# A change to a kernel

A Trainium2 kernel in raw Bass. Each change is traced through the code before it is run; then its result is given, and at the end why.

## The inputs

From the reference program:

~~~python
kernel_name = 'mk_adj_resnorm_d2_adj_r2_9dc927'
~~~

The reference program's inputs, by name, type and shape:

~~~text
x: float32 [4096, 128]
adj: float32 [4096, 4096]
L0_gnn_gat_W: float32 [3, 128, 128]
L0_gnn_gat_a: float32 [3, 256, 1]
L0_gnn_edge_Wih: float32 [384, 128]
L0_gnn_edge_Whh: float32 [384, 128]
L0_gnn_edge_bih: float32 [384]
L0_gnn_edge_bhh: float32 [384]
L0_gnn_node_Wih: float32 [384, 128]
L0_gnn_node_Whh: float32 [384, 128]
L0_gnn_node_bih: float32 [384]
L0_gnn_node_bhh: float32 [384]
L1_gnn_W: float32 [128, 128]
~~~

## The kernel

This version passes the check below. Parts that the changes do not touch are left out, as marked.

~~~python
from contextlib import ExitStack
import numpy as np
import concourse.bass as bass
from concourse import mybir
from concourse.alu_op_type import AluOpType as ALU
F32 = mybir.dt.float32
BF16 = mybir.dt.bfloat16
I32 = mybir.dt.int32
ACT = mybir.ActivationFunctionType
AX_X = mybir.AxisListType.X
P = 128
N = 4096
H = 128
HEADS = 3
TILES = N // P
CHUNK = 512
CHUNKS = N // CHUNK
ROWS = CHUNK // P
GROUP = 4
GROUPS = TILES // GROUP
QUARTERS = 4
QUARTER = N // QUARTERS
SPLITS = 3
SCORES = 2 * HEADS
PARTS = 1 + SPLITS * SCORES
NEG, POS, NEG_DIAG, POS_DIAG = 0, 32, 64, 96
BIG = 1e30
ALPHA = 0.2
EPS = 1e-5
def memory(nc, stack):
    def sbuf(name, shape, dtype=F32):
        return stack.enter_context(nc.sbuf_tensor(name, shape, dtype))
    def psum(name, shape, dtype=F32):
        return stack.enter_context(nc.psum_tensor(name, shape, dtype))
    def semaphore(name):
        return stack.enter_context(nc.semaphore(name))
    return sbuf, psum, semaphore
def wait(engine, semaphore, count):
    if not isinstance(count, int) or count > 0:
        engine.wait_ge(semaphore, count)
# ... lines 41 to 44 left out
def score_phase(nc, io, dram):
    with ExitStack() as stack:
        sbuf, psum, semaphore = memory(nc, stack)
        RING = 4
        x_rows = sbuf("p0_x_rows", [P, TILES, H])
# ... lines 50 to 59 left out
        adj_t = sbuf("p0_adj_t", [P, RING, ROWS, GROUP, P])
# ... lines 61 to 66 left out
        scores = sbuf("p0_scores", [SCORES, 2, CHUNK])
        most = sbuf("p0_most", [1, CHUNK])
        flag = sbuf("p0_flag", [1, 1], I32)
# ... lines 70 to 75 left out
        in_x = semaphore("p0_in_x")
# ... lines 77 to 101 left out
        def _(sync):
# ... lines 103 to 107 left out
            def load_chunk(c):
                for g in range(GROUPS):
                    slot = g % RING
                    wait(sync, group_done, GROUPS * c + g - RING + 1)
                    wait(sync, masks_ready, GROUPS * c + g - RING + 1)
# ... lines 113 to 120 left out
            sync.dma_start(dram["flag"], flag[:]).then_inc(out_flag, 16)
            sync.wait_ge(out_flag, 16)
        @block.scalar
        def _(act):
            for half in range(2):
                act.dma_start(diag[:, half], io["diag_row"][:, half * CHUNK:(half + 1) * CHUNK]
                              .broadcast_to([P, CHUNK])).then_inc(in_diag[half], 16)
# ... lines 128 to 133 left out
            def chunk_pair(i, last):
                for half in range(2):
# ... lines 136 to 145 left out
                    if not last:
                        act.dma_start(diag[:, half], io["diag_row"][:, bass.ds((c + 2) * CHUNK, CHUNK)]
                                      .broadcast_to([P, CHUNK])).then_inc(in_diag[half], 16)
# ... lines 149 to 156 left out
        def _(dve):
# ... lines 158 to 178 left out
            nc.vector.tensor_copy(flag[:], most[:, 0:1]).then_inc(u_ready, 1)
            def chunk_pair(i):
                for half in range(2):
                    c = 2 * i + half
                    for g in range(GROUPS):
                        slot = g % RING
                        n = GROUPS * c + g
                        dve.wait_ge(in_adj[slot], 16 * (GROUPS // RING * c + g // RING + 1))
# ... lines 187 to 197 left out
                    dve.wait_ge(group_done, GROUPS * (c + 1))
# ... lines 199 to 205 left out
                    nc.vector.tensor_tensor(diag_x[:], diag[:, half], x_cols[:, bass.ds(c * CHUNK, CHUNK)],
                                            ALU.mult).then_inc(diag_x_ready, 1)
# ... lines 208 to 213 left out
                    nc.vector.scalar_tensor_tensor(scores[:, half], raw[:, half], ALPHA, raw[:, half],
                                                   ALU.mult, ALU.min).then_inc(scores_ready, 1)
            dve.wait_ge(in_x, 32)
# ... lines 217 to 220 left out
            nc.vector.tensor_reduce(flag[:], most[:], AX_X, ALU.max).then_inc(flag_ready, 1)
        @block.tensor
        def _(pe):
# ... lines 224 to 228 left out
            pe.wait_ge(in_x, 32)
# ... lines 230 to 239 left out
            def chunk_pair(i):
                for half in range(2):
# ... lines 242 to 244 left out
                    for g in range(GROUPS):
                        slot = g % RING
                        pe.wait_ge(in_adj[slot], 16 * (GROUPS // RING * c + g // RING + 1))
                        pe.wait_ge(masks_ready, GROUPS * c + g + 1)
                        for k in range(GROUP):
                            t = g * GROUP + k
                            first, final = t == 0, t == TILES - 1
                            nc.tensor.matmul(ps_sums[half][:], x_rows[:, t, :], adj_t[:, slot, :, k, :],
# ... lines 253 to 261 left out
                                     start=True, stop=True).then_inc(scores_summed, 1)
            chunk_pair(0)
            with pe.Fori(1, CHUNKS // 2) as i:
                chunk_pair(i)
def attention_phase(nc, io, dram):
    with ExitStack() as stack:
        sbuf, psum, semaphore = memory(nc, stack)
# ... lines 269 to 284 stand in the diff
        row_parts = sbuf("p1_row_parts", [P, QUARTERS, TILES])
        gathered = sbuf("p1_gathered", [H, HEADS, P])
        by_head = sbuf("p1_by_head", [P, HEADS, H])
# ... lines 288 to 297 stand in the diff
        rows_summed = semaphore("p1_rows_summed")
        quarter_masked = semaphore("p1_quarter_masked")
        absent_ready = semaphore("p1_absent_ready")
        masked = semaphore("p1_masked")
        att_ready = semaphore("p1_att_ready")
        turned = semaphore("p1_turned")
        weighted_ready = semaphore("p1_weighted_ready")
        gathered_part = semaphore("p1_gathered_part")
        gathered_ready = semaphore("p1_gathered_ready")
        inverse_step = semaphore("p1_inverse_step")
        inverse_ready = semaphore("p1_inverse_ready")
        head_summed = semaphore("p1_head_summed")
        by_head_ready = semaphore("p1_by_head_ready")
        pair_ready = semaphore("p1_pair_ready")
        support_ready = semaphore("p1_support_ready")
        support_turned = semaphore("p1_support_turned")
        support_copied = semaphore("p1_support_copied")
        out_support = [semaphore(f"p1_out_support{i}") for i in range(2)]
        out_rows = semaphore("p1_out_rows")
        passed = semaphore("p1_passed")
# ... lines 318 to 325 stand in the diff
                sync.dma_start(stage[:, q], io["adj"][bass.ds(t * P, P), q * QUARTER:(q + 1) * QUARTER]) \
                    .then_inc(in_stage[q], 16)
            def load_turned(t, g):
                slot = g % RING
                wait(sync, weighted_ready, GROUPS * t + g - RING + 1)
                sync.dma_start(
                    adj_t[:, slot],
                    io["adj_t"][bass.ds(t, 1), :, g * GROUP:(g + 1) * GROUP, :]
                    .rearrange("j p c r -> p (j c) r")).then_inc(in_adj[slot], 16)
            def load(t, ahead):
                for g in range(GROUPS):
# ... lines 337 to 359 stand in the diff
                wait(pool, masked, QUARTERS * HEADS * (t - 1))
                for q in range(QUARTERS):
                    wait_apart(pool, in_stage[q], 16 * (t + 1), passed)
                    nc.gpsimd.tensor_scalar(absent[:, slot, q * QUARTER:(q + 1) * QUARTER], stage[:, q],
                                            0.0, BIG, ALU.is_le, ALU.mult).then_inc(quarter_masked, 1)
                pool.wait_ge(quarter_masked, QUARTERS * (t + 1))
                own = absent[:, slot, bass.ds(t * P, P)]
                nc.gpsimd.tensor_tensor(own, own, big_diag[:], ALU.add).then_inc(absent_ready, 1)
            def add_heads(t):
                pool.wait_ge(by_head_ready, t + 1)
                nc.gpsimd.tensor_tensor(pair_sum[:], by_head[:, 0], by_head[:, 1], ALU.add) \
                  .then_inc(pair_ready, 1)
                pool.wait_ge(pair_ready, t + 1)
                wait(pool, support_turned, t)
                nc.gpsimd.tensor_tensor(support[:], pair_sum[:], by_head[:, 2], ALU.add) \
                  .then_inc(support_ready, 1)
            def pair(i, first, last):
                for slot in range(2):
                    t = 2 * i + slot
                    if not last:
# ... lines 380 to 392 stand in the diff
                act.wait_ge(in_stage[q], 16 * (t + 1))
                wait(act, rows_summed, QUARTERS * t + q)
                nc.scalar.activation(spare[:], stage[:, q], ACT.Copy,
                                     accum_out=row_parts[:, q, bass.ds(t, 1)]).then_inc(rows_summed, 1)
            def exponentiate(t, slot, h):
                act.wait_ge(masked, QUARTERS * HEADS * t + QUARTERS * (h + 1))
                if h == 0:
                    wait(act, inverse_ready, t - 1)
# ... lines 401 to 408 stand in the diff
                act.wait_ge(inverse_ready, t + 1)
                wait(act, support_ready, t + 1)
                for h in range(HEADS):
                    last = nc.scalar.activation(by_head[:, h], ps_support[:, h * P:(h + 1) * P], ACT.Copy,
                                                scale=inverse[:, slot, 1, h:h + 1])
                last.then_inc(by_head_ready, 1)
            def store_support(t, slot, i):
                act.wait_ge(support_turned, t + 1)
                wait(act, out_support[slot], 16 * i)
                nc.scalar.copy(support_t[:, slot], ps_support[:, HEADS * P:(HEADS + 1) * P]) \
                  .then_inc(support_copied, 1)
                act.wait_ge(support_copied, t + 1)
                act.dma_start(dram["support"][:, bass.ds(t * P, P)], support_t[:, slot]) \
                   .then_inc(out_support[slot], 16)
            def pair(i, first, last):
                for slot in range(2):
                    t = 2 * i + slot
                    before, attend = not (first and slot == 0), not (last and slot)
                    if before:
                        scale_heads(t - 1, 1 - slot)
                    for h in range(HEADS):
                        if attend:
                            exponentiate(t + 1, 1 - slot, h)
                        if h < HEADS - 1 and not last:
                            sum_rows(t + 2, 2 * h)
# ... lines 434 to 455 stand in the diff
                h, q = divmod(k, QUARTERS)
                if k == 0:
                    dve.wait_ge(absent_ready, t + 1)
                    wait(dve, att_ready, HEADS * (t - 1))
                if h == 0:
                    wait_apart(dve, turned, GROUPS * (t - 2) + GROUPS // QUARTERS * (q + 1), passed)
                if q:
                    wait_apart(dve, masked, QUARTERS * HEADS * t + k, passed)
                cut = slice(q * QUARTER, (q + 1) * QUARTER)
                nc.vector.tensor_tensor_reduce(
                    out=att[:, slot, h, cut], in0=absent[:, slot, cut], in1=neg_e[:, h, cut],
                    scale=1.0, scalar=least[:, slot, h, q - 1:q] if q else 3e38,
                    op0=ALU.add, op1=ALU.min, accum_out=least[:, slot, h, q:q + 1]).then_inc(masked, 1)
            def weigh(t, g):
                n = GROUPS * t + g
                slot = g % RING
                dve.wait_ge(turned, n + 1)
                dve.wait_ge(in_adj[slot], 16 * (GROUPS // RING * t + g // RING + 1))
                wait(dve, gathered_part, n - 1)
                tile = adj_t[:, slot]
# ... lines 476 to 488 stand in the diff
                for slot in range(2):
                    t = 2 * i + slot
                    for g in range(GROUPS):
                        weigh(t, g)
                        if g == 0:
                            invert(t, slot)
                        for k in range(AHEAD + PER_TILE * g // GROUPS, AHEAD + PER_TILE * (g + 1) // GROUPS):
                            if k < PER_TILE and not (last and slot):
# ... lines 497 to 513 stand in the diff
                    pe.wait_ge(att_ready, HEADS * (t + 1))
                wait(pe, weighted_ready, n - 1)
                for k in range(GROUP):
                    c = g * GROUP + k
                    for h in range(HEADS):
                        last = nc.tensor.transpose(ps_att[g % 2][:, k, h, :],
                                                   att[:, slot, h, c * P:(c + 1) * P], identity[:])
                last.then_inc(turned, 1)
            def gather(t, g):
                pe.wait_ge(weighted_ready, GROUPS * t + g + 1)
                if g == 0:
                    wait(pe, gathered_ready, t)
                for k in range(GROUP):
                    c = g * GROUP + k
                    last = nc.tensor.matmul(ps_gathered[:, 0:HEADS * P], x_rows[:, c, :],
                                            weighted[:, g % 2, k].rearrange("p h r -> p (h r)"),
                                            start=c == 0, stop=c == TILES - 1)
                last.then_inc(gathered_part, 1)
            def project(t):
                pe.wait_ge(gathered_ready, t + 1)
                wait(pe, support_copied, t)
                for h in range(HEADS):
                    last = nc.tensor.matmul(ps_support[:, h * P:(h + 1) * P], gathered[:, h, :], w[:, h, :],
                                            start=True, stop=True)
                last.then_inc(head_summed, 1)
            def turn_support(t):
# ... lines 540 to 545 stand in the diff
                    for g in range(GROUPS):
                        if g < GROUPS - 1:
                            turn(t, slot, g + 1)
                        elif not (last and slot):
                            turn(t + 1, 1 - slot, 0)
                        gather(t, g)
                        if not (first and slot == 0):
                            if g == 0:
# ... lines 554 to 567 stand in the diff
        GATES = 3
        CELLS = 2
        w_in = sbuf("p2_w_in", [H, CELLS, GATES, H])
        w_state = sbuf("p2_w_state", [H, CELLS, GATES, H])
        bias_in = sbuf("p2_bias_in", [H, CELLS, GATES])
        bias_state = sbuf("p2_bias_state", [H, CELLS, GATES])
        bias_sum = sbuf("p2_bias_sum", [H, CELLS, GATES])
        bias_half = sbuf("p2_bias_half", [H, CELLS, GATES])
        bias_state_half = sbuf("p2_bias_state_half", [H, CELLS, GATES])
        identity = sbuf("p2_identity", [P, P])
# ... lines 578 to 580 left out
        x_rows = sbuf("p2_x_rows", [P, TILES, H])
        reset = sbuf("p2_reset", [H, CHUNK])
        update = sbuf("p2_update", [H, CHUNK])
# ... lines 584 to 594 left out
        row_parts = sbuf("p2_row_parts", [P, QUARTERS, TILES])
# ... lines 596 to 600 left out
        in_const = semaphore("p2_in_const")
# ... lines 602 to 619 left out
        inverse_ready = semaphore("p2_inverse_ready")
# ... lines 621 to 626 left out
        def _(sync):
            for c, cell in enumerate(("edge", "node")):
                sync.dma_start(w_in[:, c], io[f"{cell}_w_in"]).then_inc(in_const, 16)
                sync.dma_start(w_state[:, c], io[f"{cell}_w_state"]).then_inc(in_const, 16)
                sync.dma_start(bias_in[:, c], io[f"{cell}_bias_in"]).then_inc(in_const, 16)
                sync.dma_start(bias_state[:, c], io[f"{cell}_bias_state"]).then_inc(in_const, 16)
            sync.dma_start(identity[:], io["identity"]).then_inc(in_const, 16)
            sync.dma_start(diag[:], io["diag_cols"]).then_inc(in_const, 16)
            sync.dma_start(row_parts[:], dram["row_parts"]).then_inc(in_const, 16)
            sync.dma_start(x_rows[:], io["x"].rearrange("(t p) h -> p t h", p=P)).then_inc(in_const, 16)
            def pair(i):
                for half in range(2):
                    c = 2 * i + half
                    wait(sync, cell_ready, 2 * (c - 1))
                    wait(sync, gates_summed, 2 * (c - 1))
                    wait(sync, change_ready, 2 * (c - 1))
                    at = bass.ds(c * CHUNK, CHUNK)
                    sync.dma_start(support[:, half, 0], dram["sums"][:, at]).then_inc(in_chunk[half], 16)
                    sync.dma_start(support[:, half, 1], dram["support"][:, at]).then_inc(in_chunk[half], 16)
                    sync.dma_start(state[:, half], io["x_cols"][:, at]).then_inc(in_chunk[half], 16)
# ... lines 647 to 650 left out
            sync.dma_start(dram["x1"], mixed[:]).then_inc(out_x, 16)
            sync.wait_ge(scaled_x, TILES)
            sync.dma_start(dram["x1_scaled"], x_rows[:]).then_inc(out_x, 16)
            sync.wait_ge(out_x, 32)
        @block.gpsimd
        def _(pool):
# ... lines 657 to 661 left out
            def pair(i):
                for half in range(2):
                    for k in range(CELLS):
                        cell(CELLS * (2 * i + half) + k, half)
                    c = 2 * i + half
                    pool.wait_ge(cell_ready, CELLS * (c + 1))
                    wait(pool, both_turned, c)
                    nc.gpsimd.tensor_tensor(both[:], cell_out[:, 0], cell_out[:, 1], ALU.add) \
                      .then_inc(both_ready, 1)
# ... lines 671 to 678 left out
        def _(act):
            act.wait_ge(bias_ready, 1)
            def cell(n, k):
# ... lines 682 to 686 left out
                nc.scalar.activation(half_state[:], ps[3][:], ACT.Identity,
                                     bias=bias_state_half[:, k, 2:3], scale=0.5)
# ... lines 689 to 703 left out
            act.wait_ge(inverse_ready, 1)
# ... lines 705 to 709 left out
        def _(dve):
            dve.wait_ge(in_const, 16 * 12)
            nc.vector.tensor_tensor(bias_sum[:], bias_in[:], bias_state[:], ALU.add).then_inc(bias_step, 1)
            nc.vector.tensor_scalar(bias_state_half[:], bias_state[:], 0.5, None, ALU.mult)
            dve.wait_ge(bias_step, 1)
            nc.vector.tensor_scalar(bias_half[:], bias_sum[:], 0.5, None, ALU.mult).then_inc(bias_ready, 1)
            def cell(c, n, k):
# ... lines 717 to 722 left out
                nc.vector.tensor_tensor(pre[:], ps[2][:], gated[:], ALU.add).then_inc(pre_ready, 1)
# ... lines 724 to 730 left out
            def chunk(c):
# ... lines 732 to 734 left out
                turned = gates[0][0][:].rearrange("p (j h) -> p j h", j=ROWS)
                for j in range(ROWS):
                    last = nc.vector.scalar_tensor_tensor(
# ... lines 738 to 773 left out
        def _(pe):
# ... lines 775 to 786 left out
            def turn(c):
                pe.wait_ge(both_ready, c + 1)
                for j in range(ROWS):
                    last = nc.tensor.transpose(gates[0][0][:, j * P:(j + 1) * P], both[:, j * P:(j + 1) * P],
                                               identity[:])
                last.then_inc(both_turned, 1)
            def pair(i):
                for half in range(2):
                    c = 2 * i + half
                    wait(pe, mixed_ready, c)
                    pe.wait_ge(in_chunk[half], 48 * (i + 1))
                    for k in range(CELLS):
                        cell(CELLS * c + k, k, half)
                    turn(c)
# ... lines 801 to 803 left out
def propagate_phase(nc, io, dram, out):
    with ExitStack() as stack:
        sbuf, psum, semaphore = memory(nc, stack)
        RING = 4
        x1 = sbuf("p3_x1", [P, TILES, H])
        scaled = sbuf("p3_scaled", [P, TILES, H])
        own = sbuf("p3_own", [P, ROWS, H])
        identity = sbuf("p3_identity", [P, P])
        w1 = sbuf("p3_w1", [H, H])
        adj_t = sbuf("p3_adj_t", [P, RING, ROWS, GROUP, P])
# ... lines 814 to 822 left out
        ps_gathered = [psum(f"p3_ps_gathered{i}", [P, CHUNK]) for i in range(2)]
        ps_out = [psum(f"p3_ps_out{i}", [P, ROWS, H]) for i in range(2)]
        in_const = semaphore("p3_in_const")
# ... lines 826 to 829 left out
        gathered_ready = semaphore("p3_gathered_ready")
# ... lines 831 to 837 left out
        inverse_ready = semaphore("p3_inverse_ready")
# ... lines 839 to 843 left out
        def _(sync):
            sync.dma_start(scaled[:], dram["x1_scaled"]).then_inc(in_const, 16)
            def load_chunk(c):
                for g in range(GROUPS):
# ... lines 848 to 853 left out
                    if isinstance(c, int) and g == 0:
                        sync.dma_start(identity[:], io["identity"]).then_inc(in_const, 16)
                        sync.dma_start(w1[:], io["w1_t"]).then_inc(in_const, 16)
                        sync.dma_start(x1[:], dram["x1"]).then_inc(in_const, 16)
# ... lines 858 to 861 left out
        def _(pool):
            pool.wait_ge(in_const, 64)
            def chunk(c):
                wait(pool, chunk_done, c)
                nc.gpsimd.tensor_copy(own[:], scaled[:, bass.ds(c * ROWS, ROWS), :]).then_inc(own_ready, 1)
# ... lines 867 to 870 left out
        def _(act):
            def chunk(c, half):
                act.wait_ge(chunk_done, c + 1)
                wait(act, out_summed, c)
                nc.scalar.copy(gathered[:], ps_gathered[half][:]).then_inc(gathered_ready, 1)
                act.wait_ge(out_summed, c + 1)
                wait(act, mixed_ready, c)
                for j in range(ROWS):
                    last = nc.scalar.activation(relu[:, j], ps_out[half][:, j], ACT.Relu,
                                                scale=dram["d_inverse"][:, bass.ds(c * ROWS + j, 1)])
# ... lines 881 to 886 left out
            def pair(i):
                for half in range(2):
                    chunk(2 * i + half, half)
# ... lines 890 to 895 left out
        def _(dve):
            dve.wait_ge(in_const, 64)
            def chunk(c, i, half):
# ... lines 899 to 914 left out
                nc.vector.reciprocal(inverse[:], root[:]).then_inc(inverse_ready, 1)
                dve.wait_ge(inverse_ready, c + 1)
# ... lines 917 to 921 left out
            def pair(i):
                for half in range(2):
                    chunk(2 * i + half, i, half)
# ... lines 925 to 928 left out
        def _(pe):
            pe.wait_ge(in_const, 64)
            def chunk(c, half):
                wait(pe, gathered_ready, c - 1)
                for g in range(GROUPS):
                    slot = g % RING
                    pe.wait_ge(in_adj[slot], 16 * (GROUPS // RING * c + g // RING + 1))
# ... lines 936 to 945 left out
                pe.wait_ge(gathered_ready, c + 1)
# ... lines 947 to 951 left out
            def pair(i):
                for half in range(2):
                    chunk(2 * i + half, half)
# ... lines 955 to 957 left out
def two_layers(nc, io, out):
    dram = {
        "scores": nc.dram_tensor("neg_scores", [SCORES, N], F32).ap(),
        "sums": nc.dram_tensor("neighbour_sums", [H, N], F32).ap(),
        "support": nc.dram_tensor("edge_support", [H, N], F32).ap(),
        "row_parts": nc.dram_tensor("row_parts", [P, QUARTERS, TILES], F32).ap(),
        "flag": nc.dram_tensor("negative_flag", [1, 1], I32).ap(),
        "x1": nc.dram_tensor("x1", [P, TILES, H], F32).ap(),
        "x1_scaled": nc.dram_tensor("x1_scaled", [P, TILES, H], F32).ap(),
    }
    with nc.sbuf_tensor("d_inverse", [P, TILES], F32) as d_inverse:
        dram["d_inverse"] = d_inverse
        score_phase(nc, io, dram)
        attention_phase(nc, io, dram)
        update_phase(nc, io, dram)
        propagate_phase(nc, io, dram, out)
def score_selection():
    select = np.zeros((P, SCORES), np.float32)
    for h in range(HEADS):
        for score, positive_half in ((h, 0), (HEADS + h, 1)):
# ... lines 978 to 983 left out
def kernel(x, adj, L0_gnn_gat_W, L0_gnn_gat_a, L0_gnn_edge_Wih, L0_gnn_edge_Whh, L0_gnn_edge_bih,
# ... lines 985 to 987 left out
    x, adj = np.asarray(x), np.asarray(adj)
    gat_w, gat_a = np.asarray(L0_gnn_gat_W), np.asarray(L0_gnn_gat_a)
    diag = np.diagonal(adj)
    def gate_rows(w):
        return np.asarray(w).reshape(3, H, H).transpose(2, 0, 1)
    def gate_bias(b):
        return np.asarray(b).reshape(3, H).T
    arrays = {
        "x": x,
        "x_cols": x.T,
        "adj": adj,
        "adj_t": adj.reshape(TILES, P, TILES, P).transpose(0, 3, 2, 1),
        "diag_row": diag.reshape(1, N),
# ... lines 1001 to 1003 left out
        "a": gat_a.reshape(HEADS, 2, H).transpose(2, 0, 1).reshape(H, SCORES),
        "edge_w_in": gate_rows(L0_gnn_edge_Wih),
        "edge_w_state": gate_rows(L0_gnn_edge_Whh),
        "edge_bias_in": gate_bias(L0_gnn_edge_bih),
        "edge_bias_state": gate_bias(L0_gnn_edge_bhh),
        "node_w_in": gate_rows(L0_gnn_node_Wih),
        "node_w_state": gate_rows(L0_gnn_node_Whh),
        "node_bias_in": gate_bias(L0_gnn_node_bih),
# ... lines 1012 to 1017 stand in the diff
    nc = bacc.Bacc("TRN2", target_bir_lowering=False, num_devices=1, dynamic_dma_scratch_size=1024)
    io = {name: nc.dram_tensor(f"in_{name}", a.shape, mybir.dt.from_np(a.dtype), kind="ExternalInput").ap()
          for name, a in arrays.items()}
    out = nc.dram_tensor("out", (N, H), F32, kind="ExternalOutput").ap()
    two_layers(nc, io, out)
    ran = run_bass_kernel_spmd(nc, [{f"in_{name}": a for name, a in arrays.items()}], core_ids=[0])
    return ran.results[0]["out"]
~~~

## The check

Each version is built for the chip and then run in the instruction-level simulator with its race detector on. The run must end, and the outputs must be finite and agree with the reference within bounds. A version can fail by a data race, a semaphore race, a deadlock, NaN or inf, wrong values, a read of memory that it has not written, or a refusal by the build. The simulator fills memory that was never written with NaN and refuses most reads of bytes that still belong to an earlier tile.

## Change 1, to the kernel above

~~~diff
--- before.py
+++ after.py
@@ -269,16 +269,10 @@
         STAGES = QUARTERS
         RING = 4
         x_rows = sbuf("p1_x_rows", [P, TILES, H])
-        neg_e = sbuf("p1_neg_e", [P, HEADS, N])
         identity = sbuf("p1_identity", [P, P])
+        flag = sbuf("p1_flag", [1, 1], I32)
         big_diag = sbuf("p1_big_diag", [P, P], BF16)
         w = sbuf("p1_w", [H, HEADS, H])
-        stage = sbuf("p1_stage", [P, STAGES, QUARTER])
-        spare = sbuf("p1_spare", [P, QUARTER], BF16)
-        absent = sbuf("p1_absent", [P, 2, N], BF16)
-        att = sbuf("p1_att", [P, 2, HEADS, N])
-        adj_t = sbuf("p1_adj_t", [P, RING, GROUP, P])
-        weighted = sbuf("p1_weighted", [P, 2, GROUP, HEADS, P])
         least = sbuf("p1_least", [P, 2, HEADS, QUARTERS])
         total = sbuf("p1_total", [P, 2, HEADS])
         inverse = sbuf("p1_inverse", [P, 2, 2, HEADS])
@@ -288,10 +282,32 @@
         pair_sum = sbuf("p1_pair_sum", [P, H])
         support = sbuf("p1_support", [P, H])
         support_t = sbuf("p1_support_t", [H, 2, P])
+        with ExitStack() as plain:
+            place, _, _ = memory(nc, plain)
+            any_rows = place("p1_any_rows", [P, N])
+            any_adj_t = place("p1_any_adj_t", [P, TILES, P])
+            any_neg_e = place("p1_any_neg_e", [P, 2, N])
+            any_att = place("p1_any_att", [P, 2, N])
+            any_weighted = place("p1_any_weighted", [P, 2, GROUP, P])
+            any_off_diag = place("p1_any_off_diag", [P, P])
+        neg_e = sbuf("p1_neg_e", [P, HEADS, N])
+        stage = sbuf("p1_stage", [P, STAGES, QUARTER])
+        spare = sbuf("p1_spare", [P, QUARTER], BF16)
+        absent = sbuf("p1_absent", [P, 2, N], BF16)
+        att = sbuf("p1_att", [P, 2, HEADS, N])
+        adj_t = sbuf("p1_adj_t", [P, RING, GROUP, P])
+        weighted = sbuf("p1_weighted", [P, 2, GROUP, HEADS, P])
         ps_att = [psum(f"p1_ps_att{i}", [P, GROUP, HEADS, P]) for i in range(2)]
         ps_gathered = psum("p1_ps_gathered", [P, CHUNK])
         ps_support = psum("p1_ps_support", [P, CHUNK])
         in_const = semaphore("p1_in_const")
+        in_x = semaphore("p1_in_x")
+        in_any_const = semaphore("p1_in_any_const")
+        in_flag = semaphore("p1_in_flag")
+        in_any_rows = semaphore("p1_in_any_rows")
+        in_any_adj = semaphore("p1_in_any_adj")
+        in_any_e = semaphore("p1_in_any_e")
+        any_step = semaphore("p1_any_step")
         in_e = semaphore("p1_in_e")
         in_stage = [semaphore(f"p1_in_stage{i}") for i in range(STAGES)]
         in_adj = [semaphore(f"p1_in_adj{i}") for i in range(RING)]
@@ -318,8 +334,19 @@
         block = stack.enter_context(nc.Block())
         @block.sync
         def _(sync):
+            sync.dma_start(flag[:], dram["flag"]).then_inc(in_flag, 16)
             sync.dma_start(identity[:], io["identity"]).then_inc(in_const, 16)
             sync.dma_start(w[:], io["w"]).then_inc(in_const, 16)
+            def load_any(t):
+                wait(sync, weighted_ready, HEADS * GROUPS * t)
+                sync.dma_start(any_rows[:], io["adj"][bass.ds(t * P, P), :]).then_inc(in_any_rows, 16)
+                sync.dma_start(any_adj_t[:], io["adj_t"][bass.ds(t, 1)].rearrange("j p c r -> p (j c) r")) \
+                    .then_inc(in_any_adj, 16)
+                for h in range(HEADS):
+                    wait(sync, masked, HEADS * t + h)
+                    for sign in range(2):
+                        row = dram["scores"][sign * HEADS + h:sign * HEADS + h + 1, :]
+                        sync.dma_start(any_neg_e[:, sign], row.broadcast_to([P, N])).then_inc(in_any_e, 16)
             def load_quarter(t, q):
                 wait(sync, rows_summed, QUARTERS * (t - 1) + q + 1)
                 wait(sync, quarter_masked, QUARTERS * (t - 1) + q + 1)
@@ -337,23 +364,32 @@
                     load_turned(t, g)
                     if ahead and g >= GROUPS - QUARTERS:
                         load_quarter(t + 3, g - (GROUPS - QUARTERS))
-            for q in range(QUARTERS):
-                load_quarter(0, q)
-            for h in range(HEADS):
-                sync.dma_start(neg_e[:, h, :], dram["scores"][h:h + 1, :].broadcast_to([P, N])) \
-                    .then_inc(in_e, 16)
-            sync.dma_start(x_rows[:], io["x"].rearrange("(t p) h -> p t h", p=P)).then_inc(in_const, 16)
-            for t in (1, 2):
+            sync.wait_ge(in_flag, 16)
+            negative = sync.value_load(flag[0:1, 0:1], min_val=0, max_val=N)
+            with sync.If(negative > 0):
+                sync.dma_start(any_off_diag[:], io["off_diagonal"]).then_inc(in_any_const, 16)
+                sync.dma_start(x_rows[:], io["x"].rearrange("(t p) h -> p t h", p=P)).then_inc(in_x, 16)
+                load_any(0)
+                with sync.Fori(1, TILES) as t:
+                    load_any(t)
+            with sync.Else():
                 for q in range(QUARTERS):
-                    load_quarter(t, q)
-            load(0, True)
-            with sync.Fori(1, TILES - 3) as t:
-                load(t, True)
-            for t in range(TILES - 3, TILES):
-                load(t, False)
+                    load_quarter(0, q)
+                for h in range(HEADS):
+                    sync.dma_start(neg_e[:, h, :], dram["scores"][h:h + 1, :].broadcast_to([P, N])) \
+                        .then_inc(in_e, 16)
+                sync.dma_start(x_rows[:], io["x"].rearrange("(t p) h -> p t h", p=P)).then_inc(in_x, 16)
+                for t in (1, 2):
+                    for q in range(QUARTERS):
+                        load_quarter(t, q)
+                load(0, True)
+                with sync.Fori(1, TILES - 3) as t:
+                    load(t, True)
+                for t in range(TILES - 3, TILES):
+                    load(t, False)
         @block.gpsimd
         def _(pool):
-            pool.wait_ge(in_const, 48)
+            pool.wait_ge(in_const, 32)
             nc.gpsimd.tensor_scalar(big_diag[:], identity[:], BIG, None, ALU.mult).then_inc(support_ready, 1)
             pool.wait_ge(support_ready, 1)
             def mask_tile(t, slot):
@@ -380,13 +416,20 @@
                         mask_tile(t + 2, slot)
                     if not (first and slot == 0):
                         add_heads(t - 1)
-            mask_tile(0, 0)
-            mask_tile(1, 1)
-            pair(0, True, False)
-            with pool.Fori(1, TILES // 2 - 1) as i:
-                pair(i, False, False)
-            pair(TILES // 2 - 1, False, True)
-            add_heads(TILES - 1)
+            pool.wait_ge(in_flag, 16)
+            negative = pool.value_load(flag[0:1, 0:1], min_val=0, max_val=N)
+            with pool.If(negative > 0):
+                add_heads(0)
+                with pool.Fori(1, TILES) as t:
+                    add_heads(t)
+            with pool.Else():
+                mask_tile(0, 0)
+                mask_tile(1, 1)
+                pair(0, True, False)
+                with pool.Fori(1, TILES // 2 - 1) as i:
+                    pair(i, False, False)
+                pair(TILES // 2 - 1, False, True)
+                add_heads(TILES - 1)
         @block.scalar
         def _(act):
             def sum_rows(t, q):
@@ -401,8 +444,15 @@
                 nc.scalar.activation(att[:, slot, h, :], att[:, slot, h, :], ACT.Exp,
                                      bias=least[:, slot, h, QUARTERS - 1:QUARTERS], scale=-1.0,
                                      accum_out=total[:, slot, h:h + 1]).then_inc(att_ready, 1)
-            def scale_heads(t, slot):
-                act.wait_ge(gathered_part, GROUPS * (t + 1))
+            def exponentiate_any(t):
+                for h in range(HEADS):
+                    act.wait_ge(masked, HEADS * t + h + 1)
+                    if h == 0:
+                        wait(act, inverse_ready, t)
+                    nc.scalar.activation(any_att[:, 0], any_att[:, 0], ACT.Exp, bias=least[:, 0, h, 0:1],
+                                         scale=-1.0, accum_out=total[:, 0, h:h + 1]).then_inc(att_ready, 1)
+            def scale_heads(t, slot, parts=GROUPS):
+                act.wait_ge(gathered_part, parts * (t + 1))
                 nc.scalar.copy(gathered[:], ps_gathered[:, 0:HEADS * P]
                                .rearrange("p (h r) -> p h r", h=HEADS)).then_inc(gathered_ready, 1)
                 act.wait_ge(head_summed, t + 1)
@@ -434,22 +484,36 @@
                             sum_rows(t + 2, 2 * h + 1)
                     if before:
                         store_support(t - 1, 1 - slot, i - 1 + slot)
-            for t in range(2):
-                for q in range(QUARTERS):
-                    sum_rows(t, q)
-            for h in range(HEADS):
-                exponentiate(0, 0, h)
-            pair(0, True, False)
-            with act.Fori(1, TILES // 2 - 1) as i:
-                pair(i, False, False)
-            pair(TILES // 2 - 1, False, True)
-            scale_heads(TILES - 1, 1)
-            store_support(TILES - 1, 1, TILES // 2 - 1)
-            act.wait_ge(rows_summed, QUARTERS * TILES)
-            act.dma_start(dram["row_parts"], row_parts[:]).then_inc(out_rows, 16)
-            act.wait_ge(out_rows, 16)
-            for slot in range(2):
-                act.wait_ge(out_support[slot], 16 * TILES // 2)
+            act.wait_ge(in_flag, 16)
+            negative = act.value_load(flag[0:1, 0:1], min_val=0, max_val=N)
+            with act.If(negative > 0):
+                def any_tile(t):
+                    exponentiate_any(t)
+                    scale_heads(t, 0, HEADS * GROUPS)
+                    store_support(t, 0, t)
+                any_tile(0)
+                with act.Fori(1, TILES) as t:
+                    any_tile(t)
+                act.dma_start(dram["row_parts"], row_parts[:]).then_inc(out_rows, 16)
+                act.wait_ge(out_rows, 16)
+                act.wait_ge(out_support[0], 16 * TILES)
+            with act.Else():
+                for t in range(2):
+                    for q in range(QUARTERS):
+                        sum_rows(t, q)
+                for h in range(HEADS):
+                    exponentiate(0, 0, h)
+                pair(0, True, False)
+                with act.Fori(1, TILES // 2 - 1) as i:
+                    pair(i, False, False)
+                pair(TILES // 2 - 1, False, True)
+                scale_heads(TILES - 1, 1)
+                store_support(TILES - 1, 1, TILES // 2 - 1)
+                act.wait_ge(rows_summed, QUARTERS * TILES)
+                act.dma_start(dram["row_parts"], row_parts[:]).then_inc(out_rows, 16)
+                act.wait_ge(out_rows, 16)
+                for slot in range(2):
+                    act.wait_ge(out_support[slot], 16 * TILES // 2)
         @block.vector
         def _(dve):
             def mask_scores(t, slot, k):
@@ -476,13 +540,47 @@
                 nc.vector.tensor_tensor(weighted[:, g % 2], ps_att[g % 2][:],
                                         tile.unsqueeze(2).broadcast_to([P, GROUP, HEADS, P]), ALU.mult) \
                   .then_inc(weighted_ready, 1)
-            def invert(t, slot):
+            def invert(t, slot, former=1):
                 dve.wait_ge(att_ready, HEADS * (t + 1))
-                wait(dve, by_head_ready, t - 1)
+                wait(dve, by_head_ready, t - former)
                 nc.vector.tensor_scalar(inverse[:, slot, 0], total[:, slot], float(HEADS), None, ALU.mult) \
                   .then_inc(inverse_step, 1)
                 dve.wait_ge(inverse_step, t + 1)
                 nc.vector.reciprocal(inverse[:, slot, 1], inverse[:, slot, 0]).then_inc(inverse_ready, 1)
+            STEPS = 1 + 5 * HEADS
+            def mask_any(t):
+                def settled(n, instruction):
+                    instruction.then_inc(any_step, 1)
+                    dve.wait_ge(any_step, STEPS * t + n + 2)
+                dve.wait_ge(in_any_rows, 16 * (t + 1))
+                nc.vector.tensor_reduce(row_parts[:, 0, bass.ds(t, 1)], any_rows[:], AX_X, ALU.add)
+                own = any_rows[:, bass.ds(t * P, P)]
+                settled(0, nc.vector.tensor_tensor(own, own, any_off_diag[:], ALU.mult))
+                for h in range(HEADS):
+                    dve.wait_ge(in_any_e, 32 * (HEADS * t + h + 1))
+                    wait(dve, turned, GROUPS * (HEADS * t + h))
+                    n = 1 + 5 * h
+                    settled(n, nc.vector.tensor_scalar(any_att[:, 0], any_rows[:], 0.0, BIG,
+                                                       ALU.is_le, ALU.mult))
+                    settled(n + 1, nc.vector.tensor_tensor(any_att[:, 0], any_att[:, 0], any_neg_e[:, 0],
+                                                           ALU.add))
+                    settled(n + 2, nc.vector.tensor_scalar(any_att[:, 1], any_rows[:], 0.0, BIG,
+                                                           ALU.is_ge, ALU.mult))
+                    settled(n + 3, nc.vector.tensor_tensor(any_att[:, 1], any_att[:, 1], any_neg_e[:, 1],
+                                                           ALU.add))
+                    settled(n + 4, nc.vector.tensor_tensor(any_att[:, 0], any_att[:, 0], any_att[:, 1],
+                                                           ALU.min))
+                    nc.vector.tensor_reduce(least[:, 0, h, 0:1], any_att[:, 0], AX_X, ALU.min) \
+                      .then_inc(masked, 1)
+                    dve.wait_ge(in_any_adj, 16 * (t + 1))
+                    for g in range(GROUPS):
+                        m = GROUPS * (HEADS * t + h) + g
+                        dve.wait_ge(turned, m + 1)
+                        wait(dve, gathered_part, m - 1)
+                        nc.vector.tensor_tensor(any_weighted[:, g % 2], ps_att[g % 2][:, :, 0, :],
+                                                any_adj_t[:, g * GROUP:(g + 1) * GROUP], ALU.mult) \
+                          .then_inc(weighted_ready, 1)
+                invert(t, 0, former=0)
             AHEAD = 3
             PER_TILE = QUARTERS * HEADS
             def pair(i, last):
@@ -497,17 +595,28 @@
                                 mask_scores(t + 1, 1 - slot, k)
                             elif k >= PER_TILE and not last:
                                 mask_scores(t + 2, slot, k - PER_TILE)
-            dve.wait_ge(in_e, 16 * HEADS)
-            for k in range(PER_TILE):
-                mask_scores(0, 0, k)
-            for k in range(AHEAD):
-                mask_scores(1, 1, k)
-            pair(0, False)
-            with dve.Fori(1, TILES // 2 - 1) as i:
-                pair(i, False)
-            pair(TILES // 2 - 1, True)
+            dve.wait_ge(in_flag, 16)
+            negative = dve.value_load(flag[0:1, 0:1], min_val=0, max_val=N)
+            with dve.If(negative > 0):
+                dve.wait_ge(in_any_const, 16)
+                nc.vector.memset(row_parts[:], 0.0).then_inc(any_step, 1)
+                dve.wait_ge(any_step, 1)
+                mask_any(0)
+                with dve.Fori(1, TILES) as t:
+                    mask_any(t)
+            with dve.Else():
+                dve.wait_ge(in_e, 16 * HEADS)
+                for k in range(PER_TILE):
+                    mask_scores(0, 0, k)
+                for k in range(AHEAD):
+                    mask_scores(1, 1, k)
+                pair(0, False)
+                with dve.Fori(1, TILES // 2 - 1) as i:
+                    pair(i, False)
+                pair(TILES // 2 - 1, True)
         @block.tensor
         def _(pe):
+            pe.wait_ge(in_const, 32)
             def turn(t, slot, g):
                 n = GROUPS * t + g
                 if g == 0:
@@ -540,6 +649,28 @@
                 pe.wait_ge(support_ready, t + 2)
                 nc.tensor.transpose(ps_support[:, HEADS * P:(HEADS + 1) * P], support[:], identity[:]) \
                   .then_inc(support_turned, 1)
+            def any_tile(t):
+                for h in range(HEADS):
+                    pe.wait_ge(att_ready, HEADS * t + h + 1)
+                    if h == 0:
+                        wait(pe, gathered_ready, t)
+                    for g in range(GROUPS):
+                        m = GROUPS * (HEADS * t + h) + g
+                        wait(pe, weighted_ready, m - 1)
+                        for k in range(GROUP):
+                            c = g * GROUP + k
+                            last = nc.tensor.transpose(ps_att[g % 2][:, k, 0, :],
+                                                       any_att[:, 0, c * P:(c + 1) * P], identity[:])
+                        last.then_inc(turned, 1)
+                        pe.wait_ge(weighted_ready, m + 1)
+                        for k in range(GROUP):
+                            c = g * GROUP + k
+                            last = nc.tensor.matmul(ps_gathered[:, h * P:(h + 1) * P], x_rows[:, c, :],
+                                                    any_weighted[:, g % 2, k], start=c == 0,
+                                                    stop=c == TILES - 1)
+                        last.then_inc(gathered_part, 1)
+                project(t)
+                turn_support(t)
             def pair(i, first, last):
                 for slot in range(2):
                     t = 2 * i + slot
@@ -554,14 +685,22 @@
                                 project(t - 1)
                             if g == 5:
                                 turn_support(t - 1)
-            pe.wait_ge(in_const, 48)
-            turn(0, 0, 0)
-            pair(0, True, False)
-            with pe.Fori(1, TILES // 2 - 1) as i:
-                pair(i, False, False)
-            pair(TILES // 2 - 1, False, True)
-            project(TILES - 1)
-            turn_support(TILES - 1)
+            pe.wait_ge(in_flag, 16)
+            negative = pe.value_load(flag[0:1, 0:1], min_val=0, max_val=N)
+            with pe.If(negative > 0):
+                pe.wait_ge(in_x, 16)
+                any_tile(0)
+                with pe.Fori(1, TILES) as t:
+                    any_tile(t)
+            with pe.Else():
+                pe.wait_ge(in_x, 16)
+                turn(0, 0, 0)
+                pair(0, True, False)
+                with pe.Fori(1, TILES // 2 - 1) as i:
+                    pair(i, False, False)
+                pair(TILES // 2 - 1, False, True)
+                project(TILES - 1)
+                turn_support(TILES - 1)
 def update_phase(nc, io, dram):
     with ExitStack() as stack:
         sbuf, psum, semaphore = memory(nc, stack)
@@ -1012,6 +1151,7 @@
         "node_bias_state": gate_bias(L0_gnn_node_bhh),
         "w1_t": np.asarray(L1_gnn_W).T,
         "identity": np.eye(P, dtype=np.float32),
+        "off_diagonal": 1 - np.eye(P, dtype=np.float32),
         "select": score_selection(),
     }
     arrays = {name: np.ascontiguousarray(a) for name, a in arrays.items()}
~~~

### Trace

1. Hunks, in order. (a) `p1_flag` [1,1] I32 is added; the large tensors move below a block `plain` that places `any_rows`, `any_adj_t`, `any_neg_e`, `any_att`, `any_weighted`, `any_off_diag` and releases them; seven semaphores are added. (b) Sync loads `flag`, `load_any` appears, `x_rows` moves from `in_const` to `in_x`, and the old body goes into `Else`. (c) Pool waits 32 instead of 48 and branches. (d) ACT gets `exponentiate_any`, `scale_heads(..., parts=GROUPS)` and a branch. (e) DVE gets `invert(..., former=1)`, `mask_any` and a branch. (f) PE waits `in_const` 32, gets `any_tile` and a branch. (g) The host adds `off_diagonal`.

2. Space, in bytes per partition.
- Old large set: neg_e 49152, stage 16384, spare 2048, absent 16384, att 98304, adj_t 8192, weighted 12288. Sum 202752.
- x_rows 16384 gives 219136.
- Small ones: identity 512, big_diag 256, w 1536, least 96, total 24, inverse 48, row_parts 512, gathered 1536, by_head 1536, pair_sum 512, support 512, support_t 1024, d_inverse 128. Sum 8232.
- Total 227368. From 224 KiB (229376) less `dynamic_dma_scratch_size=1024`, 228352 remains, so at most 984 are free.
- The flag adds 4, or 32 if rounded; rounding total and inverse too costs 24 more. It fits by roughly 900 bytes.
- The any set is 16384+16384+32768+32768+4096+512 = 102912 and lies in the region later given to neg_e and the rest. PSUM is unchanged: two times 3 banks plus 2 is 8.

3. Do the overlapping tensors clash? `any_*` shares bytes with `neg_e`, `stage`, `absent` and `att`. Every writer of `any_*` sits under an `If(negative > 0)`, every writer of the other set under `Else`, and all five engines load the same `flag[0:1, 0:1]`. One set is touched per run.

4. Who writes `flag` before each `value_load`? Phase 0 ends with `sync.dma_start(dram["flag"], flag[:]).then_inc(out_flag, 16)` and `sync.wait_ge(out_flag, 16)`, so the DRAM word has landed. Phase 1 starts `dma_start(flag[:], dram["flag"])` with `in_flag` 16, and each engine waits 16 first. By the Trainium skill on DMA, only the full 16 means that all data landed. No other DMA uses `in_flag`.

5. What value is it? `tensor_reduce(flag[:], most[:], AX_X, ALU.max)` writes I32. The lines filling `most` are left out. The declared range is 0 to N; whether a value could leave it cannot be read here. Before this change, the phase always ran today's `Else` body and passed, which points to inputs without negatives. Both branches still need tracing.

6. Constants. `in_const` now receives identity and w only: 32. Pool waits 32 and reads identity; PE waits 32 before identity or w, then `in_x` 16 before `x_rows`. Does anyone still wait 48? Both old waits were replaced. `in_x` has one increment in each branch, so only one executes. `in_e` still reaches 48 for DVE's `16 * HEADS`.

7. `Else` paths. Sync keeps its order: quarters of tile 0, neg_e, x_rows, tiles 1 and 2, `load(0, True)`, loop 1..28, then 29..31. `scale_heads` with the default waits 8(t+1), as before; `invert` waits t-1, as before. Pool, ACT, DVE and PE keep their order. The helpers run before the branch only for `big_diag`, which reads identity after 32 and raises `support_ready` to 1 for either branch. No removed wait lacks its replacement.

8. Any branch, DVE steps. The memset raises `any_step` to 1. STEPS is 16. At t=0, n=0 the wait is 2, reached by memset plus one; h=2, n+4=15 waits 17. At t=1, n=0 it waits 18. At t=31 the last is 496+17=513 = 1+32*16.

9. Any branch, loads. At t=1 sync waits `weighted_ready` 24 before overwriting `any_rows` and `any_adj_t`. The 24th weighting is after all their reads of tile 0. For `any_neg_e` at t,h the wait is `masked` 3t+h, so the previous masks have finished. DVE waits 32(3t+h+1): at t=0,h=0 32, two DMAs; the next pair starts only after `masked` 1, so counts cannot mix.

10. Any branch, attention tile. DVE waits `turned` 8(3t+h), so PE has read the previous head. ACT waits `masked` 3t+h+1 and overwrites `any_att[:, 0]`; PE waits `att_ready` likewise. At h=0, ACT waits `inverse_ready` t before replacing `total`. `least` of tile t is rewritten only after turned, hence after the ACT read.

11. Any branch, ring of two. PE at m waits `weighted_ready` m-1 before refilling `ps_att[m%2]`, whose reader m-2 makes the count m-1. DVE waits `turned` m+1 and `gathered_part` m-1, which frees `any_weighted`. PE then waits m+1 and multiplies. For m=0, 1, 400 and 767 no wait needs a later own action. `ps_att[:, k, 0, :]` starts at 0, 1536, 3072, 4608: each 512-byte piece stays in one bank.

12. Do three heads in one `ps_gathered` bank erase each other? By the Trainium skill on PSUM, the starting matmul clears bits over the bank, not data. Head h has finished 32 chunks before head h+1 starts, so finished columns keep their data. Next tile, h=0 waits `gathered_ready` t.

13. Tail chain of the any branch. ACT waits 24(t+1) `gathered_part` and raises `gathered_ready`; `project` follows; DVE `invert` waits `att_ready` 3(t+1) and `by_head_ready` t; ACT scales and raises `by_head_ready`; pool makes `support_ready` t+2; PE turns; ACT stores, waiting `out_support[0]` 16t, ending at 512. PE does not start t+1 sooner, and DVE waits on PE only. No cycle. `row_parts` leaves after `masked` increments that follow every reduce and the memset.

14. Operand rules. GpSimd gets only SBUF operands. The weighting reads one PSUM and one SBUF input. All DVE operands start at partition 0. `off_diagonal` derives from a float32 eye, so it stays float32 and matches `any_off_diag`. The names `any_off_diag`, `in_any_const` and `in_any_rows` each have a writer before their wait.

15. Builder forms: `sync.If`, `sync.Else()` and `value_load` with bounds are new among the printed lines, and `negative` occupies one more register per engine. The Trainium skill does not say how these are checked; no printed line makes them fail.

16. Weighing. No race was found in the `Else` branch, and no missing writer or unmet count in either. The riskiest new access is the five engines' read of `flag`, closed by `wait_ge(in_flag, 16)` against a single DMA; second is the SBUF overlap, closed by the shared branch condition. Residual doubt lies in the unseen filling of `most` and builder limits. The forecast is a pass.

Verdict before the run: it passes the check (chance of passing: 80 in 100).

### Result

The version passed the check.

## Why change 1 passed

A near version failed with a semaphore race:

~~~text
SemaphoreRace: SP (I-1268) increments semaphore 131:p1_in_const from 32 to 48 and is not ordered after Pool (I-1484)'s wait for it >= 32, which can be met by SP (I-1197) (incremented it to 16), SP (I-1198) (incremented it to 32) and also by SP (I-1198) (incremented it to 32) and this update: on hardware the wait may pass after either.
~~~

From that version to this one:

~~~diff
--- before.py
+++ after.py
@@ -302,4 +302,6 @@
         ps_support = psum("p1_ps_support", [P, CHUNK])
         in_const = semaphore("p1_in_const")
+        in_x = semaphore("p1_in_x")
+        in_any_const = semaphore("p1_in_any_const")
         in_flag = semaphore("p1_in_flag")
         in_any_rows = semaphore("p1_in_any_rows")
@@ -366,6 +368,6 @@
             negative = sync.value_load(flag[0:1, 0:1], min_val=0, max_val=N)
             with sync.If(negative > 0):
-                sync.dma_start(any_off_diag[:], io["off_diagonal"]).then_inc(in_const, 16)
-                sync.dma_start(x_rows[:], io["x"].rearrange("(t p) h -> p t h", p=P)).then_inc(in_const, 16)
+                sync.dma_start(any_off_diag[:], io["off_diagonal"]).then_inc(in_any_const, 16)
+                sync.dma_start(x_rows[:], io["x"].rearrange("(t p) h -> p t h", p=P)).then_inc(in_x, 16)
                 load_any(0)
                 with sync.Fori(1, TILES) as t:
@@ -377,5 +379,5 @@
                     sync.dma_start(neg_e[:, h, :], dram["scores"][h:h + 1, :].broadcast_to([P, N])) \
                         .then_inc(in_e, 16)
-                sync.dma_start(x_rows[:], io["x"].rearrange("(t p) h -> p t h", p=P)).then_inc(in_const, 16)
+                sync.dma_start(x_rows[:], io["x"].rearrange("(t p) h -> p t h", p=P)).then_inc(in_x, 16)
                 for t in (1, 2):
                     for q in range(QUARTERS):
@@ -597,5 +599,5 @@
             negative = dve.value_load(flag[0:1, 0:1], min_val=0, max_val=N)
             with dve.If(negative > 0):
-                dve.wait_ge(in_const, 64)
+                dve.wait_ge(in_any_const, 16)
                 nc.vector.memset(row_parts[:], 0.0).then_inc(any_step, 1)
                 dve.wait_ge(any_step, 1)
@@ -615,4 +617,5 @@
         @block.tensor
         def _(pe):
+            pe.wait_ge(in_const, 32)
             def turn(t, slot, g):
                 n = GROUPS * t + g
@@ -686,10 +689,10 @@
             negative = pe.value_load(flag[0:1, 0:1], min_val=0, max_val=N)
             with pe.If(negative > 0):
-                pe.wait_ge(in_const, 64)
+                pe.wait_ge(in_x, 16)
                 any_tile(0)
                 with pe.Fori(1, TILES) as t:
                     any_tile(t)
             with pe.Else():
-                pe.wait_ge(in_const, 48)
+                pe.wait_ge(in_x, 16)
                 turn(0, 0, 0)
                 pair(0, True, False)
~~~

The likeliest place to break was `in_const`. In the passing version exactly two DMAs raise it, `identity` and `w`, and both `pool.wait_ge(in_const, 32)` and `pe.wait_ge(in_const, 32)` ask for that whole total. `x_rows` moved to `in_x` and `off_diagonal` to `in_any_const`. The new 16-count waits on these each face one DMA per run.

The near version kept both loads on `in_const`. Its Pool wait for 32 then had a third increment behind it, and Sync waited only on `in_flag` before issuing it, nothing from Pool. The message names that increment, I-1268, from 32 to 48. It is likely the `Else` load of `x_rows`; the `off_diagonal` load under `If` would fit the same counts, and the message does not say which.

The deciding rule comes from the message and the skill page on DMA: a DMA's 16 increments land separately, so a later DMA's early increments can fill a count before an earlier DMA has landed. Pool could then read `identity` before it arrived. Before change 1 all three DMAs raised `in_const` and both Pool and PE waited for the full 48. Which branch the passing check took is not printed; the other was not run.

On a chip. No chip run of this version is shown, and a pass in the simulator leaves that open.

The trace in hindsight. The forecast was right. Step 6 decided it: "`in_const` now receives identity and w only: 32", with Pool and PE both waiting for that total. It did not state why a third increment would be a race, and step 16 ranked the flag read and the SBUF overlap above it.

Step 13 is false in "DVE waits on PE only": DVE also waits on ACT through `att_ready` and `by_head_ready` in `invert`, and on Sync's loads through `in_any_rows`, `in_any_e` and `in_any_adj`. Its finding of no cycle still holds on the printed waits.

Step 5 rested on left-out lines and guessed which branch runs; step 15 guessed at registers. The result settles that the builder accepts `If` and `value_load` and that the space fits. It does not settle the branch not run.

To carry over. When a change lets a consumer wait for fewer of the DMAs counted on a shared semaphore, check that the DMAs left out move to another semaphore, or are issued only after that wait or after the DMAs it counts have landed, so that the waited count is the total of what can be in flight until it is met.
